# A change to a kernel

A Trainium2 kernel in raw Bass. Each change is traced through the code before it is run; then its result is given, and at the end why.

## The inputs

From the reference program:

~~~python
kernel_name = 'mk_gnn_resnorm_d4_gnn_r32_267b1c'
~~~

The reference program's inputs, by name, type and shape:

~~~text
x: float32 [3125, 128]
src: int32 [53125]
dst: int32 [53125]
edge_type_4: int32 [53125]
edge_weight: float32 [53125]
L0_gnn_Wq: float32 [5, 128, 128]
L0_gnn_bq: float32 [5, 128]
L0_gnn_Wk: float32 [5, 128, 128]
L0_gnn_bk: float32 [5, 128]
L0_gnn_Wv: float32 [5, 128, 128]
L0_gnn_bv: float32 [5, 128]
L0_gnn_Ws: float32 [5, 128, 128]
L0_gnn_bs: float32 [5, 128]
L0_gnn_ln_g: float32 [4, 128]
L0_gnn_ln_b: float32 [4, 128]
L1_gnn_W: float32 [4, 128, 128]
L1_gnn_attn: float32 [4, 4, 64]
L2_gnn_W1: float32 [128, 128]
L2_gnn_b1: float32 [128]
L2_gnn_W2: float32 [128, 128]
L2_gnn_b2: float32 [128]
L3_gnn_weight: float32 [128, 128]
L3_gnn_bias: float32 [128]
~~~

## The kernel

This version passes the check below. Parts that the changes do not touch are left out, as marked.

~~~python
import concourse.bass as bass
from concourse import mybir
from contextlib import ExitStack
NEG = -1.0e30
P = 128
N = 3125
D = 128
H = 4
HD = D // H
R = 4
CONVS = 5
EDGES = 53125
TG = 32
QG = TG // 4
GROUPS = -(-EDGES // (P * TG))
# ... lines 16 to 22 left out
SCALE = 1.0 / float(HD) ** 0.5
EPS = 1.0e-5
def gnn_kernel(nc, xT_in, src_c, src_row, dst_c, dst_row, prev_row, next_row, first_row, first_next, last_row,
# ... lines 26 to 37 left out
    def sem(name):
        if name not in sems:
            sems[name] = nc.alloc_semaphore(name)
        return sems[name]
# ... lines 42 to 56 left out
    with root:
# ... lines 58 to 74 left out
        with ExitStack() as scope:
            def sb(name, shape, dt=f32):
                return scope.enter_context(nc.sbuf_tensor(name, shape, dt))
# ... lines 78 to 91 left out
            with nc.Block() as block:
                @block.sync
                def _(sp):
# ... lines 95 to 98 left out
                    sp.dma_start(first_b[:, :], first_row.to_broadcast([P, T])).then_inc(in_sem, 16)
# ... lines 100 to 102 left out
                    for k, row in enumerate((first_row, first_next, last_row, last_prev)):
                        sp.dma_start(edge_i[:, k, :], row.to_broadcast([R, T])).then_inc(in_sem, 16)
                @block.scalar
                def _(act):
                    act.wait_ge(sem("setup_zero"), 1)
                    for tab in sum_tab:
                        for b in range(NB):
                            act.dma_start(tab[b * BW:(b + 1) * BW, :].rearrange("(j p) f -> p j f", p=P),
                                          zero[:, :].unsqueeze(1).to_broadcast([P, 4, D])).then_inc(sem("zeroed"), 16)
# ... lines 112 to 118 left out
                def _(dve):
# ... lines 120 to 135 left out
                    for h in range(H):
                        last = v.tensor_scalar(head_sel[:, h * HD:(h + 1) * HD], part_f[:, 0:HD], float(h * TG),
# ... lines 138 to 149 left out
                    for o in (rstF, rstB):
                        link(v.tensor_scalar(o[:, :], o[:, :], NEG, None, ALU.mult))
                    for o, a, b in ((blocks(rowrF[:, :], ROW), 2, 3), (blocks(rowrB[:, :], ROW)[:, :, ::-1], 0, 1)):
                        for h in range(H):
# ... lines 154 to 156 left out
                            link(v.tensor_scalar(o[:, :, at:at + TG], o[:, :, at:at + TG], NEG, None, ALU.mult))
        def softmax_buffers(sb, C):
            few, many = ([C, H, TG + 1], f32), ([P, C, P], f32)
            shapes = dict(L=([P, P], f32), Lc=many if C > 1 else ([P, 1], f32), pen=([P, C, P] if C > 1 else [P, 1], bf16),
# ... lines 161 to 164 left out
                          alpha=([P, 2, H, TG], f32), attE=([P, 2, H, TG], f32))
# ... lines 166 to 168 left out
        PIECES = ["tails", "carries", "maxima", "sum_tails", "sum_carries", "weights", "end"]
        LAG = QG + 4
        def linker(dve, tag, C, G, piece):
# ... lines 172 to 176 left out
            def done():
                after = PIECES[PIECES.index(piece) + 1]
                assert count[0] == LINKS[C][after], (piece, C, count)
# ... lines 180 to 193 left out
        def softmax_tails(dve, b, tag, g, G, types):
# ... lines 195 to 197 left out
            if C > 1:
                for c in range(C):
                    last = v.tensor_scalar(b["pen"][:, c, :], types[:, ds(g * P, P)], float(c), NEG, ALU.not_equal, ALU.mult)
                link(last)
                link(v.tensor_tensor(b["Lc"][:, :, :], b["pen"][:, :, :],
                                     b["L"][:, :].unsqueeze(1).to_broadcast([P, C, P]), ALU.add))
# ... lines 204 to 255 left out
        def softmax_sum_tails(dve, b, tag, g, G):
# ... lines 257 to 263 left out
            if C > 1:
                link(v.scalar_tensor_tensor(out=b["Lc"][:, :, :], in0=b["pen"][:, :, :], scalar=0.0,
                                            in1=b["ex"][:, :].unsqueeze(1).to_broadcast([P, C, P]),
                                            op0=ALU.is_equal, op1=ALU.mult))
            for c in range(C):
                last = segment_scans(b, c, (b["keep"][:, 0, :], b["keep"][:, 1, :]), exps_of(b, c), (0.0, 0.0), ALU.mult)
            last.then_inc(sem(tag + "sum_tails_ready"), 1)
            link.done()
        def softmax_sum_carries(dve, b, tag, G, pM):
# ... lines 273 to 277 left out
            link(v.tensor_tensor(b["sumF"][:, :, 0:1], b["sumF"][:, :, 0:1],
                                 pM[0:C, 0:128].rearrange("c (h t) -> c h t", h=H)[:, :, 0:1], ALU.mult))
            link(carry_scans(b, b["sumF"], b["sumB"], (b["row_keep"][:, 0, :], b["row_keep"][:, 1, :]), 0.0, ALU.mult))
            carries_out(dve, b, tag, b["sumF"], link)
            link.done()
        def softmax_weights(dve, b, tag, G, pM):
            v, C, F, B = nc.vector, b["C"], b["F"], b["B"]
            link = linker(dve, tag, C, G, "weights")
            scans_with_carries(dve, b, tag, G, pM, (b["keep"][:, 0, :], b["keep"][:, 1, :]), exps_of, ALU.mult, link, 2)
            link(v.tensor_tensor(F[:, :, :], F[:, :, :], B[:, :, :], ALU.add))
            own = b["Lc"][:, :, 0:1] if C > 1 else b["ex"][:, 0:1].unsqueeze(1)
            v.tensor_tensor(b["total"][:, :].unsqueeze(2), F[:, :, 0:1], own, ALU.subtract)
            both = F[:, 0, :]
            if C > 1:
                link(v.scalar_tensor_tensor(out=B[:, :, :], in0=b["pen"][:, :, :], scalar=0.0, in1=F[:, :, :],
                                            op0=ALU.is_equal, op1=ALU.mult))
# ... lines 294 to 301 left out
            v.tensor_tensor(b["factor"][:, :], b["total"][:, :], b["ini"][:, 0, :], ALU.mult)
            link(v.tensor_tensor(b["ex"][:, :], b["ex"][:, :], b["d"][:, :], ALU.mult))
# ... lines 304 to 327 left out
        def copy_alpha(act, b, tag, G, pM):
            act.wait_ge(sem(tag + "lt"), G + 1)
            nc.scalar.activation(b["L"][:, :], pM[:, 0:128], ACT.Copy).then_inc(sem(tag + "L_ready"), 1)
# ... lines 331 to 340 left out
        def copy_weights(act, b, tag, par, G, pX):
            act.wait_ge(sem(tag + "att_turned"), G + 1)
            nc.scalar.activation(b["attE"][:, par, :, :], pX[:, 0:128].rearrange("p (h t) -> p h t", h=H),
                                 ACT.Copy).then_inc(sem(tag + "attE"), 1)
# ... lines 345 to 372 left out
        def shifted(g, q, par, by):
            step, q = divmod(q + by, QG)
            g = g + step if step else g
            if isinstance(g, int) and not 0 <= g < GROUPS:
                return None
            return g, q, par if step % 2 == 0 else 1 - par
# ... lines 379 to 385 left out
        def all_turns(eng, turn, tail=LAG):
            def group(g, par):
                for q in range(QG):
                    turn(g, q, par)
            for g in range(3):
                group(g, g % 2)
            with eng.Fori(1, (GROUPS - 1) // 2 - 1) as k:
                group(2 * k + 1, 1)
                group(2 * k + 2, 0)
            group(GROUPS - 2, 1)
            group(LAST, 0)
            for q in range(tail):
                turn(GROUPS + q // QG, q % QG, (1 + q // QG) % 2)
        def gather_group(pool, tag, l, g, par, tab, idx_all, idx_now, rows, read="alpha", used="msg"):
# ... lines 400 to 423 left out
        def rows_there(eng, turn, half, par, q):
            eng.wait_ge(sem(f"rows{par}_{q}"), 64 * (turn * ((GROUPS + 1) // 2 - par) + half + 1))
# ... lines 426 to 432 left out
        def conv_project(l, sb, pb):
# ... lines 434 to 441 left out
            with nc.Block() as block:
                @block.sync
                def _(sp):
                    sp.dma_start(w[:, :], w0[ds(l, 1), :, :].rearrange("l p n -> (l p) n")).then_inc(loaded, 16)
                    sp.dma_start(bias[:, :], b0[ds(l, 1), :].to_broadcast([P, 3 * D])).then_inc(loaded, 16)
# ... lines 447 to 449 left out
                        sp.dma_start(kv_tab[rows, :].rearrange("(j p) f -> p j f", p=P),
                                     stage[:, b % 2, :, 0:2 * D]).then_inc(stored[b % 2], 16)
                        sp.dma_start(q_tab[rows, :].rearrange("(j p) f -> p j f", p=P),
                                     stage[:, b % 2, :, 2 * D:3 * D]).then_inc(stored[b % 2], 16)
                    sp.wait_ge(stored[0], (l + 1) * 32 * even)
                    settle(sp)
                    sp.wait_ge(stored[1], (l + 1) * 32 * odd)
                    settle(sp)
                @block.tensor
                def _(pe):
                    pe.wait_ge(loaded, 32 * (l + 1))
                    for t in range(nt):
                        if t >= 4:
                            pe.wait_ge(copied, l * nt + t - 3)
                        nc.tensor.matmul(pp[t % 4][:, 0:3 * D], xT[:, t * P:(t + 1) * P], w[:, 0:3 * D],
                                         start=True, stop=True).then_inc(prod, 1)
                @block.vector
                def _(dve):
                    dve.wait_ge(loaded, 32 * (l + 1))
                    for t in range(nt):
                        b = t // 4
                        if t % 4 == 0 and b >= 2:
                            n = even if b % 2 == 0 else odd
                            dve.wait_ge(stored[b % 2], l * 32 * n + 32 * (b // 2))
                        dve.wait_ge(prod, l * nt + t + 1)
                        nc.vector.tensor_tensor(stage[:, b % 2, t % 4, :], pp[t % 4][:, 0:3 * D], bias[:, :],
                                                ALU.add).then_inc(copied, 1)
            return w
        def conv_edges(l, sb, pb, acc):
            tag = "c_"
            kv = sb("kv", [P, 2 * TG, 2 * D])
            S = sb("S", [P, 2 * TG, P])
# ... lines 482 to 488 stand in the diff
            away = sb("away", [P, 2, 4, P])
            sm = softmax_buffers(sb, 1)
            pT = [pb(f"pT{i}", [P, 4, P]) for i in range(2)]
            pQ = [pb(f"pQ{i}", [P, 4, D]) for i in range(2)]
            pA = [pb(f"pA{i}", [P, 4, P]) for i in range(2)]
            pM = pb("pM", [P, 512])
            pX = pb("pX", [P, 512])
            def quad(g, q):
                return (l * GROUPS + g) * QG + q
            def skip(g):
                return isinstance(g, int) and g == 0
            with nc.Block() as block:
                @block.gpsimd
                def _(pool):
                    gather_all(pool, lambda g, par: gather_group(pool, tag, l, g, par, kv_tab, src_all, idx_now, kv))
                @block.sync
                def _(sp):
                    def group(g, par):
                        for q in range(QG):
                            n = quad(g, q)
                            at = bases(sp, g * TG + 4 * q)
                            if not (skip(g) and q < 4):
                                sp.wait_ge(sem(tag + "qx"), n - 3)
                                settle(sp)
                            for j in range(4):
                                sp.dma_start(qwin[:, q % 4, j, :], q_tab[ds(at[j], P), :]
                                             ).then_inc(sem(f"{tag}qwin{q % 4}"), 16)
                    group(0, 0)
                    with sp.Fori(1, GROUPS) as g:
                        group(g, None)
                @block.tensor
                def _(pe):
                    def scores_turn(g, q, par):
                        n = quad(g, q)
                        pe.wait_ge(sem(tag + "S"), n + 1)
                        if not (skip(g) and q < 2):
                            pe.wait_ge(sem(tag + "ST"), n - 1)
                        for j in range(4):
                            last = nc.tensor.transpose(pT[q % 2][:, j, :], S[:, par * TG + 4 * q + j, :], ident[:, :])
                        last.then_inc(sem(tag + "turned"), 1)
                    def scores(g, q, par):
                        n = quad(g, q)
                        pe.wait_ge(sem(tag + "ST"), n + 1)
                        pe.wait_ge(sem(f"{tag}qwin{q % 4}"), 64 * ((l * GROUPS + g) * (QG // 4) + q // 4 + 1))
                        if not (skip(g) and q < 2):
                            pe.wait_ge(sem(tag + "prod"), n - 1)
                        for j in range(4):
                            last = nc.tensor.matmul(pQ[q % 2][:, j, :], ST[:, q % 2, j, :], qwin[:, q % 4, j, :],
                                                    start=True, stop=True)
                        last.then_inc(sem(tag + "qx"), 1)
                    def sums(g, q, par):
                        m = quad(g, q)
                        pe.wait_ge(sem(tag + "msg"), m + 1)
                        if not (skip(g) and q < 2):
                            pe.wait_ge(sem(tag + "acc"), 4 * (m - 1))
                        for j in range(4):
                            last = nc.tensor.matmul(pA[q % 2][:, j, :], msg[:, q % 2, j, :],
# ... lines 546 to 552 stand in the diff
                        if after:
                            scores(*after)
                        if nxt:
                            scores_turn(*nxt)
                        if started(g):
                            turns_between(pe, sm, tag, q, G, pM, pX)
                        if late:
                            sums(*late)
# ... lines 561 to 567 stand in the diff
                        n = quad(g, q)
                        if q == 0:
                            act.wait_ge(sem(tag + "taken"), l * GROUPS + g + 1)
                        for j in range(4):
                            last = nc.scalar.activation(away[:, q % 2, j, :], iota_row[:, :], ACT.Abs,
                                                        bias=minus_rel[:, par, 4 * q + j:4 * q + j + 1])
                        last.then_inc(sem(tag + "away"), 1)
                        act.wait_ge(sem(tag + "away"), n + 1)
                        if not (isinstance(g, int) and g < 2):
                            act.wait_ge(sem(tag + "agg"), n - 2 * QG + 1)
                        s = par * TG + 4 * q
                        nc.scalar.activation(S[:, s:s + 4, :], away[:, q % 2, :, :], ACT.Relu, bias=ones[:, 0:1],
                                             scale=-1.0).then_inc(sem(tag + "S"), 1)
                    def st_copy(g, q):
                        n = quad(g, q)
                        act.wait_ge(sem(tag + "turned"), n + 1)
                        if not (skip(g) and q < 2):
# ... lines 585 to 609 stand in the diff
                            copy_weights(act, sm, tag, 1 - par, G, pX)
                        if far:
                            build(*far)
                    build(0, 0, 0)
                    build(0, 1, 0)
# ... lines 615 to 632 stand in the diff
                    def add(g, q, at, j):
                        m = quad(g, q)
                        if j == 0:
                            dve.wait_ge(sem(tag + "agg"), m + 1)
                        if not (skip(g) and q == 0 and j == 0):
                            dve.wait_ge(sem(tag + "acc"), 4 * m + j)
                        win = acc[:, ds(at[j], P)]
                        v.tensor_tensor(win, win, pA[q % 2][:, j, :], ALU.add).then_inc(sem(tag + "acc"), 1)
                    def products(g, q, par):
                        n = quad(g, q)
                        dve.wait_ge(sem(tag + "qx"), n + 1)
                        rows_there(dve, l, halved(g, par), par, q)
                        s = par * TG + 4 * q
                        if not (skip(g) and q == 0):
                            dve.wait_ge(sem(tag + "alpha"), n)
                        v.tensor_tensor(prodb[:, :, :], kv[:, s:s + 4, 0:D], pQ[q % 2][:, :, :],
                                        ALU.mult).then_inc(sem(tag + "prod"), 1)
                    def score(g, q, par):
                        dve.wait_ge(sem(tag + "prod"), quad(g, q) + 1)
                        v.tensor_reduce(sm["alpha"][:, par, :, 4 * q:4 * q + 4].rearrange("p h t -> p t h"),
                                        prodb[:, :, :].rearrange("p t (h f) -> p t h f", h=H), AX.X,
                                        ALU.add).then_inc(sem(tag + "alpha"), 1)
                    def rescale(g):
                        G = l * GROUPS + g
                        _, at = nc.values_load_multi_w_load_instructions(
                            base_i[0:1, ds(g * TG, 1)], engines=[dve.engine], min_val=0, max_val=N,
                            skip_runtime_bounds_check_because="a destination")
                        dve.wait_ge(sem(tag + "attE"), G + 1)
                        if not skip(g):
                            dve.wait_ge(sem(tag + "acc"), 4 * QG * G)
                        col = acc[:, ds(at[0], 1)]
                        v.tensor_scalar(col, col, pX[:, 128:129], None, ALU.mult).then_inc(sem(tag + "scaled"), 1)
# ... lines 665 to 671 stand in the diff
                            add(last[0], last[1], at, 0)
                        if scored(g):
                            products(g, q, par)
                        if started(g):
                            softmax_early(dve, sm, tag, q, g - 1, G, pM)
                        if last:
                            add(last[0], last[1], at, 1)
                        if late:
                            weigh(*late)
                        if last:
                            add(last[0], last[1], at, 2)
                        if scored(g):
                            score(g, q, par)
                        if last:
                            add(last[0], last[1], at, 3)
                        if nxt and nxt[1] == 0:
                            take(nxt[0], nxt[2])
                        if started(g):
                            softmax_late(dve, sm, tag, q, g - 1, G, pM, None)
                            if q == 4:
                                rescale(g - 1)
                    v.memset(acc[:, :], 0.0).then_inc(sem(tag + "clear"), 1)
                    v.memset(sm["rowF"][:, :, :], NEG)
                    v.memset(sm["sumF"][:, :, :], 0.0)
                    v.memset(sm["sumB"][:, :, :], 0.0)
                    v.memset(sm["rowB"][:, :, :], NEG).then_inc(sem(tag + "clear"), 1)
# ... lines 698 to 704 stand in the diff
            ps = [pb(f"ns_p{i}", [P, BW]) for i in range(3)]
            pm = [pb(f"ns_m{i}", [P, BW]) for i in range(4)]
            pv = pb("ns_v", [NB, BW])
            inv = sb("ns_inv", [NB, BW])
            to_row = sb("ns_to_row", [P, NB, NB])
            from_row = sb("ns_from_row", [NB, NB, P])
            cols = sb("ns_cols", [P, 3])
            v, a = nc.vector, nc.scalar
            S_ = lambda n: sem(tag + n)
            o = l * NB
            blk = lambda b: slice(b * BW, (b + 1) * BW)
            with nc.Block() as block:
                @block.sync
                def _(sp):
                    sp.dma_start(cols[:, :], extra["cols"]).then_inc(S_("cols"), 16)
                    sp.wait_ge(S_("cols"), 16 * (l + 1))
                    settle(sp)
                    if "fetch" in extra:
                        extra["fetch"](sp, S_, range(0, 8, 2))
                    if kind == "last":
                        sp.wait_ge(S_("skip"), o + NB)
                        sp.dma_start(xT[:, :], xT_in).then_inc(S_("x_again"), 16)
                        sp.wait_ge(S_("x_again"), 16)
                @block.tensor
                def _(pe):
                    if "pre" in extra:
                        extra["pre"](pe, "tensor", ps, S_, o, blk)
                    for b in range(NB):
                        pe.wait_ge(S_("h"), o + b + 1)
                        if b >= 4:
                            pe.wait_ge(S_("cent"), o + b - 3)
                        nc.tensor.matmul(pm[b % 4][:, :], mean_w[:, :], h[:, blk(b)], start=True,
# ... lines 737 to 744 left out
                    for b in range(NB):
                        if b >= 4:
                            pe.wait_ge(S_("norm"), o + b - 3)
                        nc.tensor.matmul(pm[b % 4][:, :], from_row[:, b, :], inv[:, :], start=True,
                                         stop=True).then_inc(S_("spread"), 1)
# ... lines 750 to 767 left out
                def _(dve):
                    v.memset(to_row[:, :, :], 0.0).then_inc(S_("sel0"), 1)
                    for b in range(NB):
                        v.tensor_copy(from_row[:, b, :], ident[0:NB, b:b + 1].to_broadcast([NB, P]))
# ... lines 772 to 783 left out
                    for b in range(NB):
                        dve.wait_ge(S_("spread"), o + b + 1)
                        to = h if kind == "conv" else xT
                        v.tensor_tensor(to[:, blk(b)], h[:, blk(b)], pm[b % 4][:, :], ALU.mult).then_inc(S_("norm"), 1)
# ... lines 788 to 791 left out
        def conv_nodes(l, kind, sb, pb, acc, w):
            tag = "n0_"
            v, a = nc.vector, nc.scalar
            def pre(eng, what, ps, S_, o, blk):
                if what == "tensor":
                    for b in range(NB):
                        if b >= 3:
                            eng.wait_ge(S_("sum"), o + b - 2)
                        nc.tensor.matmul(ps[b % 3][:, :], w[:, 3 * D:4 * D], xT[:, blk(b)], start=True,
                                         stop=True).then_inc(S_("skip"), 1)
# ... lines 802 to 805 left out
            def form(dve, h, s, ps, cols, S_, o, blk):
                out_ = acc if kind == "last" else h
                for b in range(NB):
                    dve.wait_ge(S_("skip"), o + b + 1)
# ... lines 810 to 824 left out
        def conv_layer(l, kind):
            with ExitStack() as keep:
                acc = maker(keep, nc.sbuf_tensor, kind)("acc", [P, NPAD])
                with ExitStack() as part:
                    wide = maker(keep, nc.sbuf_tensor, kind)
                    narrow = maker(part, nc.sbuf_tensor, kind)
                    w = conv_project(l, lambda name, *a: (wide if name == "w" else narrow)(name, *a),
# ... lines 832 to 836 left out
        def rel_project(sb, pb):
# ... lines 838 to 848 left out
            with nc.Block() as block:
# ... lines 850 to 880 left out
                def _(act):
                    act.wait_ge(folded, 1)
                    a.activation(wcat[:, :, D:RW], pw[:, :, :], ACT.Copy).then_inc(put, 1)
                    for n in range(2 * NT):
# ... lines 885 to 890 left out
                        a.activation(stage[:, b % 2, (n // 2) % 4, 2 * u:2 * u + 2, :], pr[n % 4][:, :, :],
                                     ACT.Copy).then_inc(copied, 1)
# ... lines 893 to 900 left out
        def rel_edges(sb, pb, acc, deg, type_f, mask, last_mask, cuts, idx1):
# ... lines 902 to 910 left out
            wide = sb("wide", [P, 2, 4, D])
            msg = sb("msg", [P, 2, 4, D])
# ... lines 913 to 919 left out
            sm = softmax_buffers(sb, R)
# ... lines 921 to 925 left out
            quad = lambda g, q: g * QG + q
            skip = lambda g: isinstance(g, int) and g == 0
            with nc.Block() as block:
# ... lines 929 to 932 left out
                def _(sp):
                    def group(g):
                        for q in range(QG):
                            n = quad(g, q)
                            at = bases(sp, g * TG + 4 * q)
                            if not (skip(g) and q < 4):
# ... lines 939 to 947 left out
                def _(pe):
                    def scores_turn(g, q, par):
                        n = quad(g, q)
                        pe.wait_ge(sem(tag + "S"), n + 1)
                        if not (skip(g) and q == 0):
# ... lines 953 to 956 left out
                    def scores(g, q, par):
                        n = quad(g, q)
                        pe.wait_ge(sem(tag + "ST"), n + 1)
                        pe.wait_ge(sem(f"{tag}qwin{q % 4}"), 64 * (g * (QG // 4) + q // 4 + 1))
                        if not (skip(g) and q < 2):
# ... lines 962 to 966 left out
                    def sums(g, q, par):
                        m = quad(g, q)
                        pe.wait_ge(sem(tag + "msg"), m + 1)
                        if not (skip(g) and q < 2):
                            pe.wait_ge(sem(tag + "acc"), 4 * (m - 1))
                        for j in range(4):
                            nc.tensor.matmul(pA[q % 2][:, j, :], msg[:, q % 2, j, :], S[:, par * TG + 4 * q + j, :],
                                             start=True, stop=True)
                        if not (skip(g) and q < 2):
# ... lines 976 to 979 left out
                        there = shifted(g, q, par, LAG) is not None
                        pe.wait_ge(sem(tag + "prod"), m + LAG + 1 if there else GROUPS * QG)
                        if q < 2 and not skip(g):
                            pe.wait_ge(sem(tag + "added"), 2 * (g - 1) + q + 1)
                        for j in range(4):
                            at = ((q // 2) * 4 + j) * R
                            t = 4 * q + j
                            last = nc.tensor.matmul(pQ[q % 2][:, 1, at:at + R], msg[:, q % 2, j, :],
                                                    last_now[:, par, t * R:(t + 1) * R], start=True, stop=True)
                        last.then_inc(sem(tag + "agg"), 1)
                    def turn(g, q, par):
                        nxt, after, late = (shifted(g, q, par, by) for by in (2, 1, -LAG))
                        if started(g):
                            turns_first(pe, sm, tag, q, par, g - 1, pM)
                        if after:
                            scores(*after)
                        if nxt:
                            scores_turn(*nxt)
                        if started(g):
                            turns_between(pe, sm, tag, q, g - 1, pM, pM)
                        if late:
                            sums(*late)
# ... lines 1002 to 1004 left out
                    all_turns(pe, turn, LAG + 1)
                @block.scalar
                def _(act):
                    def build(g, q, par):
                        n = quad(g, q)
# ... lines 1010 to 1021 left out
                    def st_copy(g, q):
                        n = quad(g, q)
                        act.wait_ge(sem(tag + "turned"), n + 1)
                        if not (skip(g) and q < 2):
                            act.wait_ge(sem(tag + "qx"), n - 1)
                        nc.scalar.activation(ST[:, q % 2, :, :], pT[:, :, :], ACT.Copy
                                             ).then_inc(sem(tag + "ST"), 1)
                    def spread(g, q, par):
                        m = quad(g, q)
                        if q == 0:
                            act.wait_ge(sem(tag + "attE"), g + 1)
                        if not (skip(g) and q < 2):
                            act.wait_ge(sem(tag + "msg"), m - 1)
                        src = sm["attE"][:, par, :, 4 * q:4 * q + 4].rearrange("p h t -> p t h")
                        nc.scalar.activation(wide[:, q % 2, :, :].rearrange("p t (h f) -> p t h f", h=H),
                                             src.unsqueeze(3).to_broadcast([P, 4, H, HD]), ACT.Copy
                                             ).then_inc(sem(tag + "wide"), 1)
                    def turn(g, q, par):
                        far, nxt, late = (shifted(g, q, par, by) for by in (3, 2, -LAG))
                        if started(g) and q == 0:
                            copy_alpha(act, sm, tag, g - 1, pM)
                        if started(g) and q == 2:
                            exps(act, sm, tag, g - 1, 1.0)
                        if late:
                            spread(*late)
                        if nxt:
                            st_copy(*nxt[:2])
                        if started(g) and q == 3:
                            copy_weights(act, sm, tag, 1 - par, g - 1, pM)
                        if far:
                            build(*far)
# ... lines 1053 to 1057 left out
                    all_turns(act, turn, LAG + 1)
                @block.vector
                def _(dve):
                    v = nc.vector
                    def weigh(g, q, par):
                        m = quad(g, q)
                        if q == 0:
                            take_group(dve, tag + "last_", 0, g, [(last_now[:, par, :], last_mask, R)])
                        dve.wait_ge(sem(tag + "wide"), m + 1)
                        if not (skip(g) and q < 2):
                            dve.wait_ge(sem(tag + "agg"), m - 1)
                        s = par * TG + 4 * q
                        v.tensor_tensor(msg[:, q % 2, :, :], rows[:, s:s + 4, 0:D], wide[:, q % 2, :, :],
                                        ALU.mult).then_inc(sem(tag + "msg"), 1)
                    def take(g, par):
                        v.tensor_scalar(minus_rel[:, par, :], rel[:, ds(g * TG, TG)], -1.0, None, ALU.mult
                                        ).then_inc(sem(tag + "taken"), 1)
                    def add(g, q, at, j):
                        m = quad(g, q)
                        if j == 0:
                            dve.wait_ge(sem(tag + "agg"), m + 1)
                        if not (skip(g) and q == 0 and j == 0):
# ... lines 1080 to 1085 left out
                    def picks(g, q, par):
                        n = quad(g, q)
                        if q == 0:
                            take_group(dve, tag + "mask_", 0, g, [(mask_now[:, :], mask, R)])
                        if not (skip(g) and q == 0):
                            dve.wait_ge(sem(tag + "alpha"), n)
                        own = mask_now[:, 4 * q * R:4 * (q + 1) * R].rearrange("p (t c) -> p t c", c=R)
                        v.tensor_tensor(picked[:, :, :, :], pQ[q % 2][:, 0, :].rearrange("p (t c h) -> p t c h", c=R, h=H),
                                        own.unsqueeze(3).to_broadcast([P, 4, R, H]), ALU.mult
                                        ).then_inc(sem(tag + "prod"), 1)
                    def pick(g, q):
                        n = quad(g, q)
# ... lines 1098 to 1100 left out
                    def score(g, q, par):
                        n = quad(g, q)
# ... lines 1103 to 1107 left out
                    def leak(g, q, par):
                        n = quad(g, q)
                        dve.wait_ge(sem(tag + "al"), 2 * n + 2)
                        v.scalar_tensor_tensor(out=sm["alpha"][:, par, :, 4 * q:4 * q + 4].rearrange("p h t -> p t h"),
                                               in0=al[:, :, :], scalar=0.2, in1=al[:, :, :], op0=ALU.mult,
# ... lines 1113 to 1117 left out
                    def rescale(G):
# ... lines 1119 to 1130 left out
                        dve.wait_ge(sem(tag + "attE"), G + 1)
                        link(v.tensor_tensor(carried[:, :], carried[:, :], pM[:, 128:128 + R], ALU.mult))
                        link(v.tensor_scalar(carried[:, :], carried[:, :], cuts_now[:, 0, :], None, ALU.mult))
                        dve.wait_ge(sem(tag + "acc"), 4 * QG * G)
                        v.tensor_scalar(carry[:, :], carried[:, :], cuts_now[:, 1, :], None, ALU.mult)
                        link(v.tensor_reduce(acc[:, ds(at[0], 1)], carried[:, :], AX.X, ALU.add))
                        settle(dve)
                    def turn(g, q, par):
                        nxt, late, last = (shifted(g, q, par, by) for by in (4, -LAG, -LAG - 1))
                        reads = q in (4, 5) and not (isinstance(g, int) and g < 2)
                        if late:
                            weigh(*late)
                        at = bases(dve, last[0] * TG + 4 * last[1]) if last else None
                        if scored(g):
                            dve.wait_ge(sem(tag + "qx"), quad(g, q) + 1)
# ... lines 1146 to 1155 left out
                        if started(g):
                            softmax_early(dve, sm, tag, q, g - 1, g - 1, pM)
# ... lines 1158 to 1169 left out
                        if nxt and nxt[1] == 0:
                            take(nxt[0], nxt[2])
                        if started(g):
                            softmax_late(dve, sm, tag, q, g - 1, g - 1, pM, type_f)
# ... lines 1174 to 1176 left out
                    v.memset(sm["rowF"][:, :, :], NEG)
                    v.memset(sm["sumF"][:, :, :], 0.0)
                    v.memset(sm["sumB"][:, :, :], 0.0)
                    v.memset(sm["rowB"][:, :, :], NEG).then_inc(sem(tag + "clear"), 1)
# ... lines 1181 to 1183 left out
                    all_turns(dve, turn, LAG + 1)
        def rel_prepare(sb, type_f, mask, last_mask, cuts, idx1):
# ... lines 1186 to 1192 left out
            with nc.Block() as block:
                @block.sync
                def _(sp):
                    sp.dma_start(tc_i[:, :], type_c).then_inc(sem("rt_in"), 16)
                    sp.dma_start(ends_i[:, 0, :], dst_c).then_inc(sem("rt_in"), 16)
                    for k, row in enumerate((first_row, last_row, last_prev)):
                        sp.dma_start(ends_i[:, 1 + k, :], row.to_broadcast([P, T])).then_inc(sem("rt_in"), 16)
# ... lines 1200 to 1202 left out
                def _(dve):
# ... lines 1204 to 1212 left out
                    v.tensor_tensor(at_end[:, :].rearrange("p (g t) -> p g t", t=TG), tiles(0),
                                    end.to_broadcast([P, GROUPS, TG]), ALU.is_equal)
                    v.tensor_tensor(cuts[:, 0, :].unsqueeze(2), tiles(1)[:, :, 0:1], tiles(3)[:, :, 0:1], ALU.is_equal)
                    v.tensor_tensor(cuts[:, 1, :].unsqueeze(2), tiles(1)[:, :, 0:1], end, ALU.is_equal
                                    ).then_inc(sem("rt"), 1)
                    dve.wait_ge(sem("rt"), 2)
                    v.tensor_tensor(cuts[:, 1, :], cuts[:, 1, :], cuts[:, 0, :], ALU.mult)
                    for c in range(R):
                        own, last = (m[:, :].rearrange("p (t c) -> p t c", c=R)[:, :, c] for m in (mask, last_mask))
                        v.tensor_scalar(own, t_f[:, :], float(c), None, ALU.is_equal)
                        v.scalar_tensor_tensor(out=last, in0=t_f[:, :], scalar=float(c), in1=at_end[:, :],
                                               op0=ALU.is_equal, op1=ALU.mult)
                    v.scalar_tensor_tensor(out=idx1[:, :], in0=t_f[:, :], scalar=float(NPAD), in1=s_f[:, :],
                                           op0=ALU.mult, op1=ALU.add)
# ... lines 1227 to 1259 left out
        def rel_layer(dinv_f, dinv_n):
            with ExitStack() as part:
                rel_project(maker(part, nc.sbuf_tensor, "_r"), maker(part, nc.psum_tensor, "_r"))
            with ExitStack() as keep:
                wide = maker(keep, nc.sbuf_tensor, "_r")
                acc = wide("acc", [P, NPAD])
                deg = wide("deg", [1, NPAD])
# ... lines 1267 to 1282 left out
        def plain_project(tag, x, w, dinv_n, sb, pb):
# ... lines 1284 to 1287 left out
            with nc.Block() as block:
# ... lines 1289 to 1304 left out
                def _(act):
                    for t in range(NT):
# ... lines 1307 to 1311 left out
                        nc.scalar.activation(stage[:, b % 2, t % 4, :], pp[t % 4][:, :], ACT.Copy,
                                             scale=scale).then_inc(copied, 1)
        def plain_edges(tag, turn, acc, sb, pb):
# ... lines 1315 to 1320 left out
            quad = lambda g, q: g * QG + q
            skip = lambda g: isinstance(g, int) and g == 0
            with nc.Block() as block:
# ... lines 1324 to 1328 left out
                def _(pe):
                    def group(g, par, half):
                        for q in range(QG):
                            n = quad(g, q)
                            pe.wait_ge(sem(tag + "S"), n + 1)
                            rows_there(pe, turn, half, par, q)
                            if not (skip(g) and q < 2):
# ... lines 1336 to 1345 left out
                def _(dve):
                    v = nc.vector
                    def build(g, q):
                        if not (skip(g) and q < 2):
                            dve.wait_ge(sem(tag + "agg"), quad(g, q) - 1)
# ... lines 1351 to 1355 left out
                    def add(g, q, first):
                        n = quad(g, q)
# ... lines 1358 to 1387 left out
        def gcn_form(w, acc, dinv_f):
# ... lines 1389 to 1394 left out
            def combine(dve, b, ps, cols, S_, blk):
                dve.wait_ge(S_("own"), b + 1)
                t = acc[:, blk(b)]
                v.tensor_tensor(tmp[0][:, blk(b)], ps[b % 3][:, :], dinv_f[:, blk(b)], ALU.mult).then_inc(S_("own_read"), 1)
# ... lines 1399 to 1401 left out
                v.tensor_tensor(t, t, dinv_f[:, blk(b)], ALU.mult).then_inc(S_("gc"), 1)
# ... lines 1403 to 1407 left out
        def gcn_layer(dinv_f, dinv_n):
            v, a = nc.vector, nc.scalar
            blk = lambda b: slice(b * BW, (b + 1) * BW)
            with ExitStack() as keep:
                wide = maker(keep, nc.sbuf_tensor, "_g")
                acc, y = wide("acc", [P, NPAD]), wide("y", [P, NPAD])
                wa, wb, cols1 = wide("wa", [P, D]), wide("wb", [P, D]), wide("cols1", [P, 3])
                tmp[0] = wide("tmp", [P, NPAD])
# ... lines 1416 to 1459 left out
        def scatter_edges(ew, sb, pb):
# ... lines 1461 to 1464 left out
            before = sb("before", [P, P])
# ... lines 1466 to 1476 left out
            now = {k: sb(k + "_now", [P, TG]) for k in ("rel", "ew", "src", "srd")}
            pG = [pb(f"pG{i}", [P, 4, P]) for i in range(2)]
            pY = [pb(f"pY{i}", [P, 4, D]) for i in range(2)]
            quad = lambda g, q: g * QG + q
            skip = lambda g: isinstance(g, int) and g == 0
# ... lines 1482 to 1485 left out
            with nc.Block() as block:
                @block.gpsimd
                def _(pool):
                    nc.gpsimd.iota(part_i[:, :], pattern=[[0, 1]], base=NPAD, channel_multiplier=1
                                   ).then_inc(sem(tag + "iota"), 1)
                    def group(g):
                        for q in range(QG):
                            n = quad(g, q)
# ... lines 1494 to 1496 left out
                            if not (skip(g) and q < 2):
# ... lines 1498 to 1508 left out
                def _(sp):
                    def group(g):
                        for q in range(QG):
                            n = quad(g, q)
                            at = bases(sp, g * TG + 4 * q)
                            if not (skip(g) and q < 4):
# ... lines 1515 to 1521 left out
                            sp.dma_start(srcb[:, q % 4, :], src_row[:, ds((g * TG + 4 * q) * P, 4 * P)].to_broadcast([P, 4 * P])
# ... lines 1523 to 1525 left out
                def _(pe):
                    def group(g):
                        for q in range(QG):
                            n = quad(g, q)
                            pe.wait_ge(sem(tag + "built"), n + 1)
                            if not (skip(g) and q < 2):
# ... lines 1532 to 1538 left out
                            if not (skip(g) and q < 2):
# ... lines 1540 to 1546 left out
                def _(act):
                    def group(g):
                        for q in range(QG):
                            n = quad(g, q)
                            act.wait_ge(sem(tag + "g"), n + 1)
                            if not (skip(g) and q < 2):
                                act.wait_ge(sem(tag + "y"), n - 1)
                            a.activation(Gs[:, q % 2, :, :], pG[q % 2][:, :, :], ACT.Copy).then_inc(sem(tag + "g_out"), 1)
                            act.wait_ge(sem(tag + "y"), n + 1)
                            if not skip(g):
                                act.wait_ge(sem(f"{tag}added{q}"), 64 * g)
                            a.activation(ys[:, 4 * q:4 * q + 4, :], pY[q % 2][:, :, :], ACT.Copy).then_inc(sem(tag + "y_out"), 1)
                    groups(act, group)
                @block.vector
                def _(dve):
                    def take(g):
                        take_group(dve, tag, 0, g, [(now["rel"][:, :], rel, 1), (now["ew"][:, :], ew, 1),
                                                    (now["src"][:, :], src_f, 1)])
                    def build(g, q, j):
                        n = quad(g, q)
                        if j == 0:
                            dve.wait_ge(sem(f"{tag}in{q % 4}"), 80 * (g * (QG // 4) + q // 4 + 1))
                            if not (skip(g) and q < 2):
                                dve.wait_ge(sem(tag + "g"), n - 1)
                        t = 4 * q + j
                        v.tensor_scalar(Sw[:, q % 2, j, :], iota_row[:, :], now["rel"][:, t:t + 1],
                                        now["ew"][:, t:t + 1], ALU.is_equal, ALU.mult)
                        ins = v.tensor_scalar(same[:, q % 2, j, :], srcb[:, q % 4, j * P:(j + 1) * P],
                                              now["src"][:, t:t + 1], None, ALU.is_equal)
                        if j == 3:
                            ins.then_inc(sem(tag + "built"), 1)
                    def group(g):
                        take_group(dve, tag + "srd_", 0, g, [(now["srd"][:, :], src_d, 1)])
                        for q in range(QG):
                            n = quad(g, q)
                            last = isinstance(g, int) and g == GROUPS - 1 and q == QG - 1
                            nxt = None if last else (g, q + 1) if q < QG - 1 else (g + 1, 0)
                            dve.wait_ge(sem(tag + "built"), n + 1)
                            if nxt and nxt[1] == 0:
                                settle(dve)
                                take(nxt[0])
                            if not (skip(g) and q == 0):
                                dve.wait_ge(sem(tag + "cnt"), n)
                            v.tensor_tensor(ahead[:, :, :], same[:, q % 2, :, :],
                                            before[:, :].unsqueeze(1).to_broadcast([P, 4, P]), ALU.mult
                                            ).then_inc(sem(tag + "ahead"), 1)
                            if nxt:
                                build(*nxt, 0)
                            dve.wait_ge(sem(tag + "ahead"), n + 1)
                            if not (skip(g) and q == 0):
                                dve.wait_ge(sem(tag + "idx"), n)
                            v.tensor_reduce(cnt[:, :], ahead[:, :, :], AX.X, ALU.add).then_inc(sem(tag + "cnt"), 1)
                            if nxt:
                                build(*nxt, 1)
                            dve.wait_ge(sem(tag + "cnt"), n + 1)
                            v.scalar_tensor_tensor(out=cnt[:, :], in0=cnt[:, :], scalar=0.0,
                                                   in1=now["srd"][:, 4 * q:4 * q + 4], op0=ALU.is_equal,
                                                   op1=ALU.mult).then_inc(sem(tag + "first"), 1)
                            if nxt:
                                build(*nxt, 2)
                            dve.wait_ge(sem(tag + "first"), n + 1)
                            if not skip(g):
# ... lines 1609 to 1611 left out
                            if nxt:
                                build(*nxt, 3)
# ... lines 1614 to 1628 left out
        def scatter_layer():
            v = nc.vector
            tag = "w_"
            with ExitStack() as keep:
                wide = maker(keep, nc.sbuf_tensor, "_w")
                w, ew = wide("w", [P, D]), wide("ew", [P, T])
# ... lines 1635 to 1645 left out
                with ExitStack() as part:
# ... lines 1647 to 1668 left out
                    def form(dve, h, s, ps, cols, S_, o, blk):
                        for b in range(NB):
# ... lines 1671 to 1674 left out
                            v.scalar_tensor_tensor(out=t, in0=t, scalar=0.01, in1=t, op0=ALU.mult, op1=ALU.max
# ... lines 1676 to 1699 left out
def kernel(**inputs):
# ... lines 1701 to 1706 left out
    src = np.concatenate([z["src"], np.zeros(pad, np.int32)])
# ... lines 1708 to 1711 left out
    nxt = np.concatenate([dst[1:], np.full(1, -1, np.int32)])
# ... lines 1713 to 1719 left out
    for h in range(H):
        a1[:, :, h, h * HD:(h + 1) * HD] = z["L1_gnn_attn"].reshape(R, H, 2, HD)[:, h]
    zero = np.zeros((D, 2), np.float32)
    arrays = {
        "xT_in": np.concatenate([z["x"], np.zeros((NPAD - N, D), np.float32)]).T,
        "src_c": cols(src), "src_row": src.reshape(1, T * P), "dst_c": cols(dst), "dst_row": rows(dst), "prev_row": rows(prev), "next_row": rows(nxt),
# ... lines 1726 to 1745 left out
~~~

## The check

Each version is built for the chip and then run in the instruction-level simulator with its race detector on. The run must end, and the outputs must be finite and agree with the reference within bounds. A version can fail by a data race, a semaphore race, a deadlock, NaN or inf, wrong values, a read of memory that it has not written, or a refusal by the build. The simulator fills memory that was never written with NaN and refuses most reads of bytes that still belong to an earlier tile.

## Change 1, to the kernel above

~~~diff
--- before.py
+++ after.py
@@ -482,7 +482,6 @@
             ST = sb("ST", [P, 2, 4, P])
             qwin = sb("qwin", [P, 4, 4, D])
             prodb = sb("prodb", [P, 4, D])
-            wide = sb("wide", [P, 2, 4, D])
             msg = sb("msg", [P, 2, 4, D])
             idx_now = sb("idx_now", [P, 2, TG], i32)
             minus_rel = sb("minus_rel", [P, 2, TG])
@@ -546,7 +545,7 @@
                                                     S[:, par * TG + 4 * q + j, :], start=True, stop=True)
                         last.then_inc(sem(tag + "agg"), 1)
                     def turn(g, q, par):
-                        nxt, after, late = (shifted(g, q, par, by) for by in (2, 1, -LAG))
+                        nxt, after, late = (shifted(g, q, par, by) for by in (2, 1, -LAG - 1))
                         if started(g):
                             G = l * GROUPS + g - 1
                             turns_first(pe, sm, tag, q, par, G, pM)
@@ -561,7 +560,7 @@
                     scores_turn(0, 0, 0)
                     scores_turn(0, 1, 0)
                     scores(0, 0, 0)
-                    all_turns(pe, turn, LAG + 1)
+                    all_turns(pe, turn, LAG + 2)
                 @block.scalar
                 def _(act):
                     def build(g, q, par):
@@ -585,25 +584,13 @@
                             act.wait_ge(sem(tag + "qx"), n - 1)
                         nc.scalar.activation(ST[:, q % 2, :, :], pT[q % 2][:, :, :], ACT.Copy
                                              ).then_inc(sem(tag + "ST"), 1)
-                    def spread(g, q, par):
-                        m = quad(g, q)
-                        if q == 0:
-                            act.wait_ge(sem(tag + "attE"), l * GROUPS + g + 1)
-                        if not (skip(g) and q < 2):
-                            act.wait_ge(sem(tag + "msg"), m - 1)
-                        src = sm["attE"][:, par, :, 4 * q:4 * q + 4].rearrange("p h t -> p t h")
-                        nc.scalar.activation(wide[:, q % 2, :, :].rearrange("p t (h f) -> p t h f", h=H),
-                                             src.unsqueeze(3).to_broadcast([P, 4, H, HD]), ACT.Copy
-                                             ).then_inc(sem(tag + "wide"), 1)
                     def turn(g, q, par):
-                        far, nxt, late = (shifted(g, q, par, by) for by in (3, 2, -LAG))
+                        far, nxt = (shifted(g, q, par, by) for by in (3, 2))
                         G = l * GROUPS + g - 1
                         if started(g) and q == 0:
                             copy_alpha(act, sm, tag, G, pM)
                         if started(g) and q == 2:
                             exps(act, sm, tag, G, SCALE)
-                        if late:
-                            spread(*late)
                         if nxt:
                             st_copy(*nxt[:2])
                         if started(g) and q == 3:
@@ -615,18 +602,22 @@
                     st_copy(0, 0)
                     st_copy(0, 1)
                     build(0, 2, 0)
-                    all_turns(act, turn, LAG + 1)
+                    all_turns(act, turn, LAG + 2)
                 @block.vector
                 def _(dve):
                     v = nc.vector
                     def weigh(g, q, par):
                         m = quad(g, q)
-                        dve.wait_ge(sem(tag + "wide"), m + 1)
+                        if q == 0:
+                            dve.wait_ge(sem(tag + "attE"), l * GROUPS + g + 1)
                         if not (skip(g) and q < 2):
                             dve.wait_ge(sem(tag + "agg"), m - 1)
                         s = par * TG + 4 * q
-                        v.tensor_tensor(msg[:, q % 2, :, :], kv[:, s:s + 4, D:2 * D], wide[:, q % 2, :, :],
-                                        ALU.mult).then_inc(sem(tag + "msg"), 1)
+                        att = sm["attE"][:, par, :, 4 * q:4 * q + 4].rearrange("p h t -> p t h")
+                        heads = lambda x: x.rearrange("p t (h f) -> p t h f", h=H)
+                        v.tensor_tensor(heads(msg[:, q % 2, :, :]), heads(kv[:, s:s + 4, D:2 * D]),
+                                        att.unsqueeze(3).to_broadcast([P, 4, H, HD]), ALU.mult
+                                        ).then_inc(sem(tag + "msg"), 1)
                     def take(g, par):
                         v.tensor_scalar(minus_rel[:, par, :], rel[:, ds(g * TG, TG)], -1.0, None, ALU.mult
                                         ).then_inc(sem(tag + "taken"), 1)
@@ -665,7 +656,7 @@
                         dve.wait_ge(sem(tag + "scaled"), G + 1)
                         settle(dve)
                     def turn(g, q, par):
-                        nxt, late, last = (shifted(g, q, par, by) for by in (4, -LAG, -LAG - 1))
+                        nxt, late, last = (shifted(g, q, par, by) for by in (4, -LAG, -LAG - 2))
                         G = l * GROUPS + g - 1
                         at = bases(dve, last[0] * TG + 4 * last[1]) if last else None
                         if last:
@@ -698,7 +689,7 @@
                     dve.wait_ge(sem(tag + "clear"), 2 * (l + 1))
                     settle(dve)
                     take(0, 0)
-                    all_turns(dve, turn, LAG + 1)
+                    all_turns(dve, turn, LAG + 2)
         def node_stage(tag, l, kind, sb, pb, extra):
             h = sb("ns_h", [P, NPAD])
             s = sb("ns_s", [P, NPAD])
~~~

### Trace

1. The diff, in order.
 - Buffers: `wide` [P, 2, 4, D] is dropped from `conv_edges`; SBUF shrinks.
 - PE `turn`: `late` moves from -LAG to -LAG - 1, so `sums` runs one turn later. It touches `msg`, `S`, `pA`, and semaphores `msg`, `acc`, `agg`.
 - PE tail: LAG + 1 becomes LAG + 2.
 - Scalar: `spread` and its calls go, with waits on `attE` and `msg` and the `wide` increment. Tail is LAG + 2.
 - Vector `weigh`: waits on `attE` at q == 0 instead of `wide`, and reads `sm["attE"]` with a broadcast.
 - Vector `turn`: `last` moves from -LAG - 1 to -LAG - 2, so `add` runs one turn later. Tail is LAG + 2.

2. Numbers. TG = 32, QG = 8, LAG = 12, GROUPS = ceil(53125 / 4096) = 13. Number the turns T = 8g + q and the quads of layer 0 likewise. `weigh(m)` runs on the Vector queue at T = m + 12, as before. `sums(m)` runs on PE at m + 13 (was m + 12). `add(m)` runs on Vector at m + 14 (was m + 13). The last quad is 103: weighed at 115, summed at 116, added at 117. `all_turns` issues 8·13 + 14 = 118 turns, 0 to 117, so the tail drains exactly.

3. Are the new operands of `weigh` legal? `att` is [P, 4, H, HD] with free steps 1, TG, 0. `kv` has steps 256, 32, 1 and `msg` 128, 32, 1, so each has three free dimensions. The Trainium skill's page on DVE scalar operands names the tensor-tensor layout as three 3-D patterns, and its SBUF page keeps partitions outside the element steps, by the channel count. Three free dimensions fit. All operands are in SBUF and start at partition 0, so the different-quadrant condition does not arise. D = 128 splits as 4·32. No fault here.

4. Who writes `attE` before `weigh` reads it? `copy_weights` writes `attE[:, par, :, :]` and increments `attE`. It is called at turn (g, 3) for group g - 1 with 1 - par. `weigh(g-1, 0)` comes at turn (g, 4) and waits `l * GROUPS + g + 1` with its own g, the count that includes this group. For quads 1 to 7 the Vector queue is already past that wait. The read is ordered.

5. Can `copy_weights` for group g + 2 overwrite `attE[par]` while `weigh(g, 7)` reads it? Formerly reader and writer were both on Scalar. Now the reader is on Vector, and the writer waits only `att_turned`. `weigh(8g+7)` raises `msg`; `sums` waits `msg` at m + 1 and raises `agg`; `add` waits `agg` at m + 1 on Vector at turn 8g + 21. The overwrite is at turn (g + 3, 3) = 8g + 27. Its `att_turned` stems from weights of group g + 2, computed on Vector in turns of group g + 3, after that `agg` wait. The exact PE waits on those weights are in lines left out, but the schedule has six turns of separation. Nothing printed points to a race.

6. `msg` and `pA` slots. `weigh(m)` waits `agg` ≥ m - 1, so `sums(m-2)` has finished with `msg[m % 2]`. At Vector turn T that is quad T - 14, summed at PE turn T - 1. `sums(m)` waits `acc` ≥ 4(m - 1), so all adds of m - 2 are done; at PE turn T that is quad T - 15, added at Vector turn T - 1. Both close.

7. Does `build` still meet `sums` without a cycle? `build(n)` at Scalar turn n - 3 waits `agg` ≥ n - 15, which is quad n - 16. For T = 20, n = 23 needs quad 7, summed at PE turn 20 (formerly 19). PE turn 20 itself needs `S` only up to quad 22, built at Scalar turn 19, and `ST` of quad 21, copied at Scalar turn 19. `build` is last in its Scalar turn, so earlier Scalar work of turn 20 is already issued. No cycle from this pair.

8. Besides `add` itself, the remaining reader of the moved counter is `rescale`, which the diff does not alter. In Vector `turn`: `if q == 4:` then `rescale(g - 1)`, after all four `add` calls of that turn. Inside: `if not skip(g):` then `dve.wait_ge(sem(tag + "acc"), 4 * QG * G)`. The question is whether the adds it asks for have been issued by then.
 - Turn (1, 4), T = 12: `rescale(0)`, and `skip(0)` holds, so there is no `acc` wait.
 - Turn (2, 4), T = 20: `rescale(1)`, with G = 1 in layer 0. It waits `acc` ≥ 4·8·1 = 32, that is quads 0 to 7 all added.
 - `last` in that turn is `shifted(2, 4, par, -14)`: divmod(-10, 8) = (-2, 6), which is quad (0, 6). The adds issued up to and including this turn cover quads 0 to 6: 7·4 = 28 increments.
 - Quad 7 is added at turn 21, on the same Vector queue, behind this wait.

9. Check against the old schedule: with -13, divmod(-9, 8) = (-2, 7), so quad 7 was added in turn 20 before `rescale`, giving exactly 32. The constants matched only with the old lag.

10. Could another increment supply the missing four? Within `conv_edges` the printed increments of `sem(tag + "acc")` come only from `add`, one each. For the static turn g = 2 no other printed place raises it. The Vector queue is in order, so its wait at 32 holds back the adds that would raise the count from 28. The shortage repeats at later groups: `rescale(γ)` comes at turn 8γ + 12, while quad 8γ - 1 is added at 8γ + 13.

11. Around the stall: PE and Scalar soon stop too. PE turn 21 waits for `msg` of quad 8, which `weigh` already gave at turn 20, so `sums(8)` can run, but scores soon need `prod` from Vector. Nothing there raises `acc`.

12. Weighing. Slots, operands and `attE` hold on the printed lines. The certain fault, on every schedule, is the Vector queue waiting at turn (2, 4) for `acc` = 32 with only 28 increments ahead of the wait. No earlier fault appears in the traced turns. The forecast is a hang in the first convolution layer.

Verdict before the run: it deadlocks (chance of passing: 3 in 100).

### Result

The version deadlocked.

~~~text
DeadlockException: Deadlock detected!
simulate(): machine quiescent with 21 timeline(s) still parked — deadlock:
  Core 0: DVE waits for an instruction of its own.
  The program has branches, so an instruction said to be still to come may never run.
  Core 0: DVE is stuck at I-32610 (FusedRegOps, just before kernel.py:655): c_acc (Sem149) is 28 and must be >= 32. DVE I-4648 (TensorTensor, kernel.py:631) adds 1 on each pass of its loop, and DVE is stuck in that loop at I-32610; 447 more instructions would add to it.
  Core 0: PL is stuck at I-982 (EventSemaphore, just before kernel.py:414): c_msg (Sem130) is 9 and must be >= 10. DVE I-4614 (TensorTensor, kernel.py:618) adds 1 on each pass of its loop, and DVE is stuck in that loop at I-32610; 111 more instructions would add to it.
  Core 0: SP is stuck at I-1632 (EventSemaphore, just before kernel.py:513): c_qx (Sem135) is 23 and must be >= 24. PE I-1842 (Matmult, kernel.py:535) adds 1 on each pass of its loop, and PE is stuck in that loop at I-2313; 111 more instructions would add to it.
  Core 0: PE is stuck at I-2313 (Matmult, kernel.py:535): c_prod (Sem139) is 21 and must be >= 22. DVE I-
~~~

## Trying a fix

Steps 8 to 10 found it: the message's c_acc (Sem149), 28 against 32, is the wait in `rescale(1)`, with quad 7 added one turn later. A repair must put `rescale` between quads 7 and 8; turn q == 5 does, and keeps the new lags.

~~~diff
--- before.py
+++ after.py
@@ -680,5 +680,5 @@
                         if started(g):
                             softmax_late(dve, sm, tag, q, g - 1, G, pM, None)
-                            if q == 4:
+                            if q == 5:
                                 rescale(g - 1)
                     v.memset(acc[:, :], 0.0).then_inc(sem(tag + "clear"), 1)
~~~

At turn (2, 5) quad 7 brings `acc` to 32 before `rescale(1)`, and quad 8 follows at (2, 6). The last group fits too: `rescale(12)` at turn 109, its first add at 110. The new risk is `pX[:, 128:129]`, read one turn later: PE lines left out may reuse it or wait for `scaled`, though likely only for the next group. A later fault hidden by the hang is possible, but a pass is favoured. Chance of passing: 87 in 100.

The patched version passed the check.

The pass bears out that `rescale` now finds its adds issued, and no later fault stopped the run; it was not run on a chip. The patch cures the fault: the wait keeps its value, and the change keeps its dropped buffer and new lags. It gives up only the old slot of `rescale`, one turn earlier. That PE reuses `pX[:, 128:129]` only for the next group was a guess at left-out lines; the run raised nothing against it.

## Why change 1 failed

The rule is in `rescale`: `dve.wait_ge(sem(tag + "acc"), 4 * QG * G)` asks for every add of the earlier groups, and those adds stand on its own in-order queue. Before the change, `-LAG - 1` placed the last of them just ahead of it.

A chip would hang too (not run): the code's wait is unsatisfiable. The Trainium skill calls the VectorE queue strict FIFO and lists unsatisfiable waits as a cause of hangs.

The trace in hindsight. The forecast was right. Steps 8 to 10 decided it, and they hold. Step 11's account of the later stalls agrees with the message: PE is parked in `scores` of quad 23, in turn 22, for want of a product from Vector. Step 5 rested partly on left-out PE waits for the weights; the failing run stopped too early to test it, but the patched version keeps that `attE` access and passed the simulator's race detector.

To carry over. When a pipeline lag in a software-pipelined loop is lengthened, recompute every unchanged wait on the moved stage's counter, above all one on the same in-order queue: count the increments issued before it at its first unskipped turn. Then check that the waiting step still falls before the next group's first update.
